# A change to a kernel

A Trainium2 kernel in Tile for eight cores. Each change is traced through the code before it is run; then its result is given, and at the end why.

## The inputs

From the reference program:

~~~python
kernel_name = 'mk_flamingo_gated_d1_seqx_r8_6c934b'
~~~

The reference program's inputs, by name, type and shape, before any split over the cores:

~~~text
x: bfloat16 [16, 128, 256]
ctx_2048: bfloat16 [16, 128, 256]
mask_Bx1x2048_fk1: bfloat16 [16, 1, 256]
g_xattn: bfloat16 [1]
g_ffn: bfloat16 [1]
L0_xattn_Wq: bfloat16 [128, 128]
L0_xattn_bq: bfloat16 [128]
L0_xattn_Wk: bfloat16 [128, 128]
L0_xattn_bk: bfloat16 [128]
L0_xattn_Wv: bfloat16 [128, 128]
L0_xattn_bv: bfloat16 [128]
L0_ffn_W_gate: bfloat16 [16, 256]
L0_ffn_W_qkv: bfloat16 [768, 256]
~~~

## The kernel

This version passes the check below.

~~~python
import math
from concourse import bass, mybir
from concourse.masks import make_identity
F32 = mybir.dt.float32
BF16 = mybir.dt.bfloat16
U32 = mybir.dt.uint32
ALU = mybir.AluOpType
ACTF = mybir.ActivationFunctionType
AX = mybir.AxisListType
ENG = mybir.EngineType
CORES = ("core_a", "core_b", "hbm")
def input_shard_spec():
    return {
        "x": (CORES, None, None),
        "ctx_2048": (CORES, None, None),
        "mask_Bx1x2048_fk1": (CORES, None, None),
    }
def kernel(tc, ins, outs):
    nc = tc.nc
    out = outs[0]
    x, ctx, msk = ins["x"], ins["ctx_2048"], ins["mask_Bx1x2048_fk1"]
    with (
        tc.sbuf_pool(name="const", bufs=1) as cp,
        tc.sbuf_pool(name="work", bufs=2) as wp,
        tc.sbuf_pool(name="probs", bufs=4) as pp,
        tc.psum_pool(name="ps_s", bufs=2) as ps_s,
        tc.psum_pool(name="ps_o", bufs=2) as ps_o,
        tc.psum_pool(name="ps_m", bufs=2) as ps_m,
    ):
        sched = tc.manual_schedule(engines={ENG.PE, ENG.Activation, ENG.DVE, ENG.Pool, ENG.SP})
        sched.__enter__()
        x_sb = cp.tile([128, 2, 256], BF16, name="x_sb")
        c_sb = cp.tile([128, 2, 256], BF16, name="c_sb")
        w3 = cp.tile([128, 3, 128], BF16, name="w3")
        wl = cp.tile([98, 256], BF16, name="wl")
        bvrow = cp.tile([1, 128], BF16, name="bvrow")
        cbf = cp.tile([128, 8], BF16, name="cbf")
        ident = cp.tile([128, 128], BF16, name="ident")
        def col(ap):
            return ap.rearrange("(p a) -> p a", a=1)
        with nc.allow_non_contiguous_dma(reason="columns"):
            nc.sync.dma_start(out=x_sb[:, 0, :], in_=x[0])
            nc.scalar.dma_start(out=w3[:, 1, :], in_=ins["L0_xattn_Wk"][:, :])
            nc.scalar.dma_start(out=c_sb[:, 0, :], in_=ctx[0])
            nc.sync.dma_start(out=w3[:, 0, :], in_=ins["L0_xattn_Wq"][:, :])
            nc.sync.dma_start(out=cbf[:, 0:1], in_=col(ins["L0_xattn_bk"][:]))
            nc.sync.dma_start(out=cbf[:, 1:2], in_=col(ins["L0_xattn_bq"][:]))
            nc.scalar.preload_act_table_set("natural_log_exp_and_others")
            nc.sync.dma_start(out=w3[:, 2, :], in_=ins["L0_xattn_Wv"][:, :])
            nc.sync.dma_start(out=cbf[:, 2:6], in_=msk[:, :, :].rearrange("b a (s p) -> p (b a s)", p=128))
            nc.sync.dma_start(out=bvrow[0:1], in_=ins["L0_xattn_bv"][:].rearrange("(a f) -> a f", a=1))
            nc.sync.dma_start(out=c_sb[:, 1, :], in_=ctx[1])
            nc.sync.dma_start(out=x_sb[:, 1, :], in_=x[1])
            nc.sync.dma_start(out=cbf[:, 6:7], in_=col(ins["g_xattn"][:]).to_broadcast([128, 1]))
            nc.sync.dma_start(out=cbf[:, 7:8], in_=col(ins["g_ffn"][:]).to_broadcast([128, 1]))
            pid = nc.sync.partition_id()
            for a in range(3):
                nc.sync.dma_start(out=wl[32 * a : 32 * a + 32, :],
                                  in_=ins["L0_ffn_W_qkv"][bass.ds(pid * 32 + 256 * a, 32), :])
            nc.sync.dma_start(out=wl[96:98, :], in_=ins["L0_ffn_W_gate"][bass.ds(pid * 2, 2), :])
        make_identity(nc, ident[:])
        pad = cp.tile([128, 128], BF16, name="pad")
        nc.vector.memset(pad[:], 0.0)
        spare = ps_m.tile([128, 128], F32, tag="m", name="spare")
        def warm_up(n):
            for _ in range(n):
                nc.tensor.matmul(spare[:], lhsT=pad[:], rhs=pad[:], start=True, stop=True)
        warm_up(22)
        ones = cp.tile([1, 128], BF16, name="ones")
        nc.vector.memset(ones[:], 1.0)
        eps = cp.tile([128, 1], F32, name="eps")
        nc.vector.memset(eps[:], 1e-5)
        half = cp.tile([128, 1], F32, name="half")
        nc.vector.memset(half[:], -0.5)
        mcol = cp.tile([128, 1], BF16, name="mcol")
        nc.vector.memset(mcol[:], 1.0 / 256)
        def band(name, width, n):
            groups = 128 // (width * n)
            sel = cp.tile([128, n, groups], F32, name=name + "_s")
            nc.gpsimd.memset(sel[:], 1.0)
            for base, cm in ((0, 1), (width - 1, -1)):
                nc.gpsimd.affine_select(
                    out=sel[:], in_=sel[:], compare_op=ALU.is_ge, fill=0.0, base=base,
                    pattern=[[-width * cm, n], [-width * n * cm, groups]], channel_multiplier=cm,
                )
            m = cp.tile([128, n], F32, name=name)
            nc.vector.tensor_reduce(out=m[:], in_=sel[:], axis=AX.X, op=ALU.add)
            return m
        jmask = band("jmask", 8, 4)
        gmask = band("gmask", 32, 4)
        vmask = band("vmask", 16, 2)
        neg = cp.tile([128, 128], BF16, name="neg")
        nc.gpsimd.memset(neg[:], 0.0)
        nc.gpsimd.affine_select(
            out=neg[:], in_=neg[:], compare_op=ALU.is_ge, fill=-1.0e30, base=0,
            pattern=[[1, 128]], channel_multiplier=-1,
        )
        iota16 = cp.tile([128, 16], F32, name="iota16")
        nc.gpsimd.iota(iota16[:], pattern=[[1, 16]], base=0, channel_multiplier=0,
                       allow_small_or_imprecise_dtypes=True)
        vsh = [cp.tile([128, 17], BF16, name=f"vsh{b}") for b in range(2)]
        for b in range(2):
            nc.gpsimd.memset(vsh[b][:], 1.0)
        xn = cp.tile([128, 2, 256], BF16, name="xn")
        qm = cp.tile([128, 4, 2, 256], BF16, name="qm")
        km = cp.tile([128, 4, 2, 256], BF16, name="km")
        vT = cp.tile([128, 2, 2, 16, 9], BF16, name="vT")
        w3T = cp.tile([128, 3, 128], BF16, name="w3T")
        cols = cp.tile([128, 8], F32, name="cols")
        qbias = cp.tile([128, 4], F32, name="qbias")
        kbias = cp.tile([128, 4], F32, name="kbias")
        gt = cp.tile([128, 2], F32, name="gt")
        tmg = cp.tile([128, 4], F32, name="tmg")
        xt_in = cp.tile([128, 2, 2, 128], BF16, name="xt_in")
        def bn(b):
            st = cp.tile([128, 6], F32, name=f"st{b}")
            mv = cp.tile([128, 2], F32, name=f"mv{b}")
            nc.vector.bn_stats(out=st[:], in_=x_sb[:, b, :])
            nc.vector.bn_aggr(out=mv[:], in_=st[:])
            return mv
        def normed(b, mv, rs):
            nc.vector.tensor_scalar(out=xn[:, b, :], in0=x_sb[:, b, :], scalar1=mv[:, 0:1], scalar2=rs[:],
                                    op0=ALU.subtract, op1=ALU.mult)
        mv0 = bn(0)
        ln0 = cp.tile([128, 1], F32, name="ln0")
        rs0 = cp.tile([128, 1], F32, name="rs0")
        nc.scalar.activation(out=ln0[:], in_=mv0[:, 1:2], func=ACTF.Ln, bias=eps[:])
        nc.scalar.activation(out=rs0[:], in_=ln0[:], func=ACTF.Exp, scale=-0.5)
        pw = ps_m.tile([128, 3, 128], BF16, tag="m", name="pw")
        nc.tensor.transpose(pw[:, 1, :], w3[:, 1, :], ident[:])
        nc.vector.tensor_copy(w3T[:, 1, :], pw[:, 1, :])
        nc.tensor.transpose(pw[:, 0, :], w3[:, 0, :], ident[:])
        nc.vector.tensor_copy(w3T[:, 0, :], pw[:, 0, :])
        warm_up(4)
        pk0 = ps_o.tile([128, 256], F32, tag="o", name="pk0")
        nc.tensor.matmul(pk0[:], lhsT=w3T[:, 1, :], rhs=c_sb[:, 0, :], start=True, stop=True)
        warm_up(3)
        normed(0, mv0, rs0)
        nc.vector.tensor_copy(cols[:, 0:2], cbf[:, 0:2])
        nc.vector.tensor_scalar(out=qbias[:], in0=gmask[:], scalar1=cols[:, 1:2], scalar2=None, op0=ALU.mult)
        nc.vector.tensor_scalar(out=kbias[:], in0=jmask[:], scalar1=cols[:, 0:1], scalar2=None, op0=ALU.mult)
        pq0 = ps_o.tile([128, 256], F32, tag="o", name="pq0")
        nc.tensor.matmul(pq0[:], lhsT=w3T[:, 0, :], rhs=xn[:, 0, :], start=True, stop=True)
        def mask_dve(out, ps, bias, mask):
            nc.vector.tensor_scalar(out=out, in0=ps, scalar1=bias, scalar2=mask, op0=ALU.add, op1=ALU.mult)
        mask_dve(km[:, 0, 0, :], pk0[:], cols[:, 0:1], jmask[:, 0:1])
        warm_up(10)
        nc.scalar.activation(out=qm[:, 1, 0, :], in_=pq0[:], func=ACTF.Identity, bias=qbias[:, 1:2], scale=gmask[:, 1:2])
        mask_dve(qm[:, 0, 0, :], pq0[:], cols[:, 1:2], gmask[:, 0:1])
        nc.scalar.activation(out=km[:, 1, 0, :], in_=pk0[:], func=ACTF.Identity, bias=kbias[:, 1:2], scale=jmask[:, 1:2])
        mask_dve(km[:, 2, 0, :], pk0[:], cols[:, 0:1], jmask[:, 2:3])
        mask_dve(km[:, 3, 0, :], pk0[:], cols[:, 0:1], jmask[:, 3:4])
        def late_queries():
            for g in (2, 3):
                mask_dve(qm[:, g, 0, :], pq0[:], cols[:, 1:2], gmask[:, g : g + 1])
        def v_weights():
            nc.tensor.transpose(pw[:, 2, :], w3[:, 2, :], ident[:])
            nc.vector.tensor_copy(w3T[:, 2, :], pw[:, 2, :])
            nc.vector.tensor_copy(cols[:, 2:8], cbf[:, 2:8])
        def v_project(b):
            pv = ps_m.tile([128, 2, 128], F32, tag="m", name="pv")
            for s in range(2):
                nc.tensor.matmul(pv[:, s, :], lhsT=c_sb[:, b, 128 * s : 128 * s + 128], rhs=w3T[:, 2, :],
                                 start=True, stop=False)
                nc.tensor.matmul(pv[:, s, :], lhsT=ones[0:1, 0:128], rhs=bvrow[0:1, :], start=False, stop=True)
            for s in range(2):
                mc = cols[:, 2 + 2 * b + s : 3 + 2 * b + s]
                nc.vector.tensor_scalar(out=vT[:, b, s, :, 0:8], in0=pv[:, s, :].rearrange("p (h d) -> p h d", d=8),
                                        scalar1=mc, scalar2=None, op0=ALU.mult)
                nc.gpsimd.tensor_copy(vT[:, b, s, :, 8], mc.to_broadcast([128, 16]))
        def gates():
            nc.scalar.activation(out=gt[:], in_=cols[:, 6:8], func=ACTF.Exp, scale=2.0)
            nc.vector.tensor_scalar(out=gt[:], in0=gt[:], scalar1=1.0, scalar2=None, op0=ALU.add)
            nc.vector.reciprocal(gt[:], gt[:])
            nc.vector.tensor_scalar(out=gt[:], in0=gt[:], scalar1=-2.0, scalar2=1.0, op0=ALU.mult, op1=ALU.add)
            nc.vector.tensor_scalar(out=tmg[:], in0=cols[:, 2:6], scalar1=gt[:, 0:1], scalar2=None, op0=ALU.mult)
        rs1 = cp.tile([128, 1], F32, name="rs1")
        def norm1():
            mv1 = bn(1)
            ve = cp.tile([128, 1], F32, name="ve")
            nc.vector.tensor_scalar(out=ve[:], in0=mv1[:, 1:2], scalar1=1e-5, scalar2=None, op0=ALU.add)
            nc.gpsimd.tensor_tensor(out=rs1[:], in0=ve[:], in1=half[:], op=ALU.pow)
            return mv1
        q1 = cp.tile([128, 256], BF16, name="q1")
        k1 = cp.tile([128, 256], BF16, name="k1")
        def keys1():
            pk = ps_m.tile([128, 256], F32, tag="m", name="pk1")
            nc.tensor.matmul(pk[:], lhsT=w3T[:, 1, :], rhs=c_sb[:, 1, :], start=True, stop=True)
            nc.vector.tensor_scalar(out=k1[:], in0=pk[:], scalar1=cols[:, 0:1], scalar2=None, op0=ALU.add)
            for j in range(4):
                nc.vector.tensor_scalar(out=km[:, j, 1, :], in0=k1[:], scalar1=jmask[:, j : j + 1], scalar2=None,
                                        op0=ALU.mult)
        def queries1():
            pq = ps_m.tile([128, 256], F32, tag="m", name="pq1")
            nc.tensor.matmul(pq[:], lhsT=w3T[:, 0, :], rhs=xn[:, 1, :], start=True, stop=True)
            nc.vector.tensor_scalar(out=q1[:], in0=pq[:], scalar1=cols[:, 1:2], scalar2=None, op0=ALU.add)
            for g in range(4):
                nc.vector.tensor_scalar(out=qm[:, g, 1, :], in0=q1[:], scalar1=gmask[:, g : g + 1], scalar2=None,
                                        op0=ALU.mult)
        def x_transposes():
            pt = ps_m.tile([128, 2, 2, 128], BF16, tag="m", name="ptx")
            for b in range(2):
                for ct in range(2):
                    nc.tensor.transpose(pt[:, b, ct, :], x_sb[:, b, 128 * ct : 128 * ct + 128], ident[:])
            nc.vector.tensor_copy(xt_in[:], pt[:])
        wpart = cp.tile([128, 2, 98], BF16, name="wpart")
        wall = cp.tile([128, 8, 2, 98], BF16, name="wall")
        ws = cp.tile([98, 1], F32, name="ws")
        wc = cp.tile([98, 256], BF16, name="wc")
        def fw_centre():
            nc.vector.tensor_reduce(out=ws[:], in_=wl[:], axis=AX.X, op=ALU.add)
            nc.vector.tensor_scalar(out=ws[:], in0=ws[:], scalar1=-1.0 / 256, scalar2=None, op0=ALU.mult)
            nc.vector.tensor_scalar(out=wc[:], in0=wl[:], scalar1=ws[:], scalar2=None, op0=ALU.add)
        def fw_transposes():
            pt = ps_m.tile([128, 2, 128], BF16, tag="m", name="pt")
            for ct in range(2):
                nc.tensor.transpose(pt[:, ct, 0:98], wc[:, 128 * ct : 128 * ct + 128], ident[0:98, 0:98])
            nc.vector.tensor_copy(wpart[:], pt[:, :, 0:98])
        def fw_gather():
            with tc.collective(replica_groups=[list(range(8))], shared_outs=[wall[:]], sems=1) as cc:
                (recv,) = cc.sems
                inc = cc.remote_dma_broadcast_einops(wall[:].rearrange("p r t f -> p r (t f)"),
                                                     wpart[:].rearrange("p t f -> p (t f)"),
                                                     remote_sem=recv, repeat="R p f -> S p R f")
                cc.wait_inc(recv, inc, acquire=[wall[:]])
        every = [cp.tile([128, 8, 256], BF16, name=f"every{b}") for b in range(2)]
        mine = [cp.tile([128, 256], BF16, name=f"mine{b}") for b in range(2)]
        class Box:
            pass
        units = []
        for b in range(2):
            for pr in range(2):
                for j in range(4):
                    u = Box()
                    u.b, u.pr, u.j = b, pr, j
                    units.append(u)
        po = {}
        at = [cp.tile([128, 2, 16, 8], BF16, name=f"at{b}") for b in range(2)]
        xT = [cp.tile([128, 2, 128], BF16, name=f"xT{b}") for b in range(2)]
        def scores(u):
            u.sc = ps_s.tile([128, 2, 512], F32, tag="s", name="sc")
            for s in range(2):
                for gi in range(2):
                    g = 2 * u.pr + gi
                    nc.tensor.matmul(u.sc[:, gi, 256 * s : 256 * s + 256], lhsT=km[:, u.j, u.b, 128 * s : 128 * s + 128],
                                     rhs=qm[:, g, u.b, :], start=True, stop=True)
        def expo(u):
            u.p = pp.tile([128, 2, 2, 256], BF16, tag="p", name="p")
            nc.scalar.activation(out=u.p[:].rearrange("p g s t -> p (g s t)"),
                                 in_=u.sc[:].rearrange("p g f -> p (g f)"),
                                 func=ACTF.Exp, scale=1.0 / math.sqrt(8.0))
        def values(u):
            if u.j == 0:
                po[u.b, u.pr] = ps_o.tile([128, 2, 8, 9], F32, tag="o", name="po")
            o = po[u.b, u.pr]
            for gi in range(2):
                hl = 4 * gi + u.j
                for tt in range(2):
                    for s in range(2):
                        nc.tensor.matmul(
                            o[:, tt, hl, :], lhsT=u.p[:, gi, s, 128 * tt : 128 * tt + 128],
                            rhs=vT[:, u.b, s, 8 * u.pr + hl, :], start=(s == 0), stop=(s == 1),
                        )
            if u.j == 3:
                rc = wp.tile([128, 2, 8], F32, tag="rc", name="rc")
                hs = slice(8 * u.pr, 8 * u.pr + 8)
                nc.vector.reciprocal(rc[:], o[:, :, :, 8])
                nc.vector.tensor_tensor(out=rc[:], in0=rc[:],
                                        in1=tmg[:, 2 * u.b : 2 * u.b + 2].unsqueeze(2).to_broadcast([128, 2, 8]), op=ALU.mult)
                nc.vector.tensor_tensor(out=at[u.b][:, :, hs, :], in0=o[:, :, :, 0:8],
                                        in1=rc[:].unsqueeze(3).to_broadcast([128, 2, 8, 8]), op=ALU.mult)
                cs = slice(64 * u.pr, 64 * u.pr + 64)
                nc.vector.tensor_tensor(out=xT[u.b][:, :, cs], in0=at[u.b][:, :, hs, :].rearrange("p t h d -> p t (h d)"),
                                        in1=xt_in[:, u.b, :, cs], op=ALU.add)
        ff = [Box(), Box()]
        def f_square(b):
            f = ff[b]
            f.sq = cp.tile([128, 2, 128], BF16, name=f"sq{b}")
            if b == 1:
                nc.scalar.activation(out=f.sq[:], in_=xT[b][:], func=ACTF.Square)
            else:
                nc.gpsimd.tensor_tensor(out=f.sq[:], in0=xT[b][:], in1=xT[b][:], op=ALU.mult)
        def f_gate(b):
            f = ff[b]
            sq = f.sq
            f.pg = ps_m.tile([128, 18], F32, tag="m", name="pg")
            for ct in range(2):
                nc.tensor.matmul(f.pg[:, 0:16], lhsT=xT[b][:, ct, :], rhs=wall[:, :, ct, 96:98], start=(ct == 0), stop=(ct == 1))
            f.pkv = ps_o.tile([128, 2, 16, 16], F32, tag="o", name="pkv")
            def kv(a):
                for ct in range(2):
                    nc.tensor.matmul(f.pkv[:, a].rearrange("p h d -> p (h d)"), lhsT=xT[b][:, ct, :],
                                     rhs=wall[:, :, ct, 32 + 32 * a : 64 + 32 * a], start=(ct == 0), stop=(ct == 1))
            kv(0)
            for ct in range(2):
                nc.tensor.matmul(f.pg[:, 16:17], lhsT=xT[b][:, ct, :], rhs=mcol[:], start=(ct == 0), stop=(ct == 1))
            for ct in range(2):
                nc.tensor.matmul(f.pg[:, 17:18], lhsT=sq[:, ct, :], rhs=mcol[:], start=(ct == 0), stop=(ct == 1))
            f.pq = ps_m.tile([128, 256], F32, tag="m", name="pqn")
            for ct in range(2):
                nc.tensor.matmul(f.pq[:], lhsT=xT[b][:, ct, :], rhs=wall[:, :, ct, 0:32].rearrange("p (g f) e -> p f g e", f=2), start=(ct == 0), stop=(ct == 1))
            kv(1)
        def f_pick(b):
            f = ff[b]
            m8 = cp.tile([128, 8], F32, name=f"m8{b}")
            nc.vector.max(out=m8[:], in_=f.pg[:, 0:16])
            i8 = cp.tile([128, 8], U32, name=f"i8{b}")
            nc.vector.max_index(out=i8[:], in_max=m8[:], in_values=f.pg[:, 0:16])
            f.ind = cp.tile([128, 16], BF16, name=f"ind{b}")
            nc.vector.tensor_scalar(out=f.ind[:], in0=iota16[:], scalar1=i8[:, 0:1], scalar2=None, op0=ALU.is_equal)
            st = cp.tile([128, 2], F32, name=f"s2{b}")
            nc.vector.tensor_copy(st[:], f.pg[:, 16:18])
            nv = cp.tile([128, 1], F32, name=f"nv{b}")
            nc.vector.scalar_tensor_tensor(out=nv[:], in0=st[:, 0:1], scalar=st[:, 0:1], in1=st[:, 1:2],
                                           op0=ALU.mult, op1=ALU.subtract)
            f.rs = cp.tile([128, 1], F32, name=f"rsf{b}")
            if b == 1:
                ln = cp.tile([128, 1], F32, name=f"lnf{b}")
                nc.scalar.activation(out=ln[:], in_=nv[:], func=ACTF.Ln, bias=eps[:], scale=-1.0)
                nc.scalar.activation(out=f.rs[:], in_=ln[:], func=ACTF.Exp, scale=-0.5)
            else:
                nc.vector.tensor_scalar(out=nv[:], in0=nv[:], scalar1=-1.0, scalar2=1e-5, op0=ALU.mult, op1=ALU.add)
                nc.gpsimd.tensor_tensor(out=f.rs[:], in0=nv[:], in1=half[:], op=ALU.pow)
            qn = cp.tile([128, 256], BF16, name=f"qn{b}")
            f.qn = qn
            if b == 1:
                nc.scalar.copy(qn[:], f.pq[:])
            indb = f.ind[:].unsqueeze(2).to_broadcast([128, 16, 16])
            f.indb = indb
            ksel = cp.tile([128, 16, 16], BF16, name=f"ksel{b}")
            ks = cp.tile([128, 16], BF16, name=f"ks{b}")
            nc.vector.tensor_tensor(out=ksel[:], in0=f.pkv[:, 0], in1=indb, op=ALU.mult)
            with nc.allow_low_precision(reason="one nonzero term"):
                nc.vector.tensor_reduce(out=ks[:], in_=ksel[:].rearrange("p h d -> p d h"), axis=AX.X, op=ALU.add)
            ksr = cp.tile([128, 8, 16], BF16, name=f"ksr{b}")
            nc.vector.tensor_copy(ksr[:], ks[:].unsqueeze(1).to_broadcast([128, 8, 16]))
            f.ksr = ksr
            if b == 0:
                nc.vector.tensor_copy(qn[:], f.pq[:])
            f.dr = cp.tile([128, 128], BF16, name=f"dr{b}")
            nc.vector.tensor_scalar(out=f.dr[:], in0=ident[:], scalar1=f.rs[:], scalar2=None, op0=ALU.mult)
            f.m8 = m8
        def f_keys(b):
            f = ff[b]
            pks = ps_m.tile([128, 128], BF16, tag="m", name="pks")
            nc.tensor.transpose(pks[:], f.ksr[:].rearrange("p r d -> p (r d)"), ident[:])
            f.ksT = cp.tile([128, 128], BF16, name=f"ksT{b}")
            nc.vector.tensor_copy(f.ksT[:], pks[:])
        def f_heads(b):
            f = ff[b]
            pqT = ps_m.tile([128, 2, 128], F32, tag="m", name="pqT")
            for hf in range(2):
                nc.tensor.matmul(pqT[:, hf, :], lhsT=f.qn[:, 128 * hf : 128 * hf + 128], rhs=f.dr[:], start=True, stop=True)
            f.qT = cp.tile([128, 2, 2, 128], BF16, name=f"qT{b}")
            for v in range(2):
                if b == 1 and v == 1:
                    nc.scalar.activation(out=f.qT[:, v], in_=pqT[:], func=ACTF.Copy, scale=vmask[:, v : v + 1])
                else:
                    nc.vector.tensor_scalar(out=f.qT[:, v], in0=pqT[:], scalar1=vmask[:, v : v + 1], scalar2=None,
                                            op0=ALU.mult)
            f.rs4 = cp.tile([128, 1], F32, name=f"rs4{b}")
            nc.vector.tensor_scalar(out=f.rs4[:], in0=f.rs[:], scalar1=0.25, scalar2=None, op0=ALU.mult)
            f.ng = cp.tile([128, 1], F32, name=f"ng{b}")
            nc.vector.tensor_scalar(out=f.ng[:], in0=f.m8[:, 0:1], scalar1=-1.0, scalar2=f.rs[:], op0=ALU.mult, op1=ALU.mult)
        def f_vsel(b):
            f = ff[b]
            vsel = cp.tile([128, 16, 16], F32, name=f"vsel{b}")
            f.vs = cp.tile([128, 16], F32, name=f"vs{b}")
            nc.vector.tensor_tensor(out=vsel[:], in0=f.pkv[:, 1], in1=f.indb, op=ALU.mult)
            nc.vector.tensor_reduce(out=f.vs[:], in_=vsel[:].rearrange("p h d -> p d h"), axis=AX.X, op=ALU.add)
        def f_share(b):
            f = ff[b]
            eg = cp.tile([128, 16], F32, name=f"eg{b}")
            se = cp.tile([128, 1], F32, name=f"se{b}")
            nc.scalar.activation(out=eg[:], in_=f.lg[:], func=ACTF.Exp, bias=f.ng[:], scale=f.rs[:], accum_out=se[:])
            t1 = cp.tile([128, 1], F32, name=f"t1{b}")
            nc.vector.reciprocal(t1[:], se[:])
            nc.vector.tensor_scalar(out=t1[:], in0=t1[:], scalar1=f.rs[:], scalar2=gt[:, 1:2], op0=ALU.mult, op1=ALU.mult)
            nc.vector.tensor_scalar(out=vsh[b][:, 0:16], in0=f.vs[:], scalar1=t1[:], scalar2=None, op0=ALU.mult)
        def f_save(b):
            f = ff[b]
            f.lg = cp.tile([128, 16], F32, name=f"lgs{b}")
            nc.vector.tensor_copy(f.lg[:], f.pg[:, 0:16])
        def f_residual(b):
            f = ff[b]
            px = ps_m.tile([128, 256], F32, tag="m", name="px")
            for tt in range(2):
                nc.tensor.matmul(px[:, 128 * tt : 128 * tt + 128], lhsT=at[b][:, tt].rearrange("p h d -> p (h d)"),
                                 rhs=ident[:], start=True, stop=True)
            f.x1 = cp.tile([128, 256], F32, name=f"x1{b}")
            nc.vector.tensor_tensor(out=f.x1[:], in0=px[:], in1=x_sb[:, b, :], op=ALU.add)
        def f_scores(b, u):
            f = ff[b]
            f.sc = ps_s.tile([128, 2, 512], F32, tag="s", name="sf")
            for gi in range(2):
                nc.tensor.matmul(f.sc[:, gi, :], lhsT=ident[:],
                                 rhs=neg[:].unsqueeze(1).to_broadcast([128, 4, 128]), start=True, stop=True)
            for v in range(2):
                for gi in range(2):
                    g = 2 * u + gi
                    nc.tensor.matmul(f.sc[:, gi, 256 * v : 256 * v + 256],
                                     lhsT=f.ksT[32 * g : 32 * g + 32, :],
                                     rhs=f.qT[32 * g : 32 * g + 32, v].rearrange("p a q -> p (a q)"),
                                     start=False, stop=True, skip_group_check=True)
            return f.sc
        def f_exp(b, sc):
            f = ff[b]
            p = pp.tile([128, 2, 2, 2, 128], BF16, tag="p", name="pf")
            nc.scalar.activation(out=p[:].rearrange("p g v a q -> p (g v a q)"),
                                 in_=sc[:].rearrange("p g f -> p (g f)"), func=ACTF.Exp, scale=f.rs4[:])
            return p
        def f_values(b, u, p):
            f = ff[b]
            py = ps_o.tile([128, 8, 17], F32, tag="o", name="py")
            for gi in range(2):
                for hf in range(2):
                    for v in range(2):
                        hl = 4 * gi + 2 * hf + v
                        nc.tensor.matmul(py[:, hl, :], lhsT=p[:, gi, v, hf, :], rhs=vsh[b][:], start=True, stop=True)
            ry = wp.tile([128, 8], F32, tag="ry", name="ry")
            nc.vector.reciprocal(ry[:], py[:, :, 16])
            y = wp.tile([128, 8, 16], F32, tag="y", name="y")
            nc.vector.tensor_tensor(out=y[:], in0=py[:, :, 0:16], in1=ry[:].unsqueeze(2).to_broadcast([128, 8, 16]),
                                    op=ALU.mult)
            cs = slice(128 * u, 128 * u + 128)
            nc.vector.tensor_tensor(out=mine[b][:, cs], in0=f.x1[:, cs], in1=y[:].rearrange("p h d -> p (h d)"), op=ALU.add)
        def gather(b):
            with tc.collective(replica_groups=[list(range(8))], shared_outs=[every[b][:]], sems=1) as cc:
                (recv,) = cc.sems
                inc = cc.remote_dma_broadcast_einops(every[b][:], mine[b][:], remote_sem=recv, repeat="R p f -> S p R f")
                cc.wait_inc(recv, inc, acquire=[every[b][:]])
            nc.sync.dma_start(out=out[:, :, :].rearrange("(r k) p f -> k p r f", k=2)[b], in_=every[b][:])
        box = Box()
        def do_norm1():
            box.mv1 = norm1()
        after = {
            0: [v_weights, late_queries, do_norm1],
            1: [lambda: v_project(0)],
            2: [lambda: normed(1, box.mv1, rs1), x_transposes],
            3: [keys1, gates],
            4: [queries1, fw_centre],
            5: [fw_transposes, fw_gather],
            6: [lambda: v_project(1)],
            8: [lambda: f_square(0)],
            9: [lambda: f_gate(0)],
            10: [lambda: f_save(0), lambda: f_pick(0)],
            11: [lambda: f_keys(0), lambda: f_vsel(0)],
            12: [lambda: f_heads(0)],
            13: [lambda: f_residual(0)],
        }
        n, done = len(units), 0
        scores(units[0])
        for i in range(n):
            if i + 1 < n:
                scores(units[i + 1])
            expo(units[i])
            while done < i - (1 if i > 5 else 2) + 1:
                values(units[done])
                done += 1
            for fn in after.get(i, ()):
                fn()
        s00 = f_scores(0, 0)
        p00 = f_exp(0, s00)
        values(units[n - 1])
        f_square(1)
        f_gate(1)
        s01 = f_scores(0, 1)
        f_share(0)
        f_save(1)
        f_pick(1)
        f_keys(1)
        f_heads(1)
        p01 = f_exp(0, s01)
        s10 = f_scores(1, 0)
        p10 = f_exp(1, s10)
        s11 = f_scores(1, 1)
        f_vsel(1)
        f_share(1)
        f_values(0, 0, p00)
        f_values(0, 1, p01)
        p11 = f_exp(1, s11)
        f_residual(1)
        f_values(1, 0, p10)
        f_values(1, 1, p11)
        sched.__exit__(None, None, None)
        gather(0)
        gather(1)
~~~

## The check

Each version is built for the chip and then run in the instruction-level simulator with its race detector on. The run must end, and the outputs must be finite and agree with the reference within bounds. A version can fail by a data race, a semaphore race, a deadlock, NaN or inf, wrong values, a read of memory that it has not written, or a refusal by the build. The simulator fills memory that was never written with NaN and refuses most reads of bytes that still belong to an earlier tile. Tile gives a tile its slot at its first write; tiles of one tag take their slots in the order in which the code first writes them, while other ready work may be reordered; a deadlock over slots is found when the kernel is built.

## Change 1, to the kernel above

~~~diff
--- before.py
+++ after.py
@@ -437,16 +437,16 @@
             0: [v_weights, late_queries, do_norm1],
             1: [lambda: v_project(0)],
             2: [lambda: normed(1, box.mv1, rs1), x_transposes],
-            3: [keys1, gates],
-            4: [queries1, fw_centre],
-            5: [fw_transposes, fw_gather],
-            6: [lambda: v_project(1)],
+            3: [keys1],
+            4: [gates, queries1, fw_centre],
+            6: [fw_transposes, fw_gather],
+            7: [lambda: v_project(1)],
             8: [lambda: f_square(0)],
             9: [lambda: f_gate(0)],
             10: [lambda: f_save(0), lambda: f_pick(0)],
             11: [lambda: f_keys(0), lambda: f_vsel(0)],
-            12: [lambda: f_heads(0)],
-            13: [lambda: f_residual(0)],
+            13: [lambda: f_heads(0)],
+            14: [lambda: f_residual(0)],
         }
         n, done = len(units), 0
         scores(units[0])
@@ -459,9 +459,9 @@
                 done += 1
             for fn in after.get(i, ()):
                 fn()
+        values(units[n - 1])
         s00 = f_scores(0, 0)
         p00 = f_exp(0, s00)
-        values(units[n - 1])
         f_square(1)
         f_gate(1)
         s01 = f_scores(0, 1)
~~~

### Trace

1. The diff, hunk by hunk.
   - Hunk 1, trips 3 and 4: `gates` moves from after `keys1` to the head of trip 4; touches `gt`, `tmg`, `cols`.
   - Hunk 1, trips 5 to 7: `fw_transposes, fw_gather` move from 5 to 6 (tag "m" tile `pt`, `wpart`, `wall`, `recv`); `v_project(1)` moves from 6 to 7 (tag "m" tile `pv`, `vT[:, 1]`).
   - Hunk 1, trips 12 to 14: `f_heads(0)` moves to 13 (`pqT`, `qT`, `rs4`, `ng`), `f_residual(0)` to 14 (`px`, `x1`).
   - Hunk 2: `values(units[n - 1])` moves ahead of `f_scores(0, 0)` and `f_exp(0, s00)`; tags "o", "s", "p".

2. The trips of `while done < i - (1 if i > 5 else 2) + 1`. At i=0 the bound is -1, at i=1 it is 0, so nothing runs. i=2 runs values 0, i=3 values 1, i=4 values 2, i=5 values 3. At i=6 the bound is 6: values 4 and 5. i=7 runs 6, i=8 runs 7, i=9 runs 8, i=13 runs 12, i=15 runs 14. Unit 15 remains for after the loop.

3. Does any reader of `tmg` now precede its write? The first is in `if u.j == 3:`, for unit 3, issued at i=5. `gates` is issued at the end of trip 4. Its own inputs, `cols[:, 2:8]`, come from `v_weights` in trip 0. `gt[:, 1:2]` is read in `f_share`, after the loop. The margin is one trip, and it holds.

4. Does `v_project(1)` still precede the first read of `vT[:, 1]`? Unit 8 is the first with b=1, and values 8 runs at i=9; the write is in trip 7. Its inputs `c_sb[:, 1, :]`, `w3T[:, 2, :]` and `cols[:, 4:6]` were all written by trip 0 or earlier. Closed by the count in step 2.

5. Batch 1 scores: `scores(units[8])` is issued at i=7. `keys1` remains in trip 3 and `queries1` in trip 4, so `km[:, :, 1]` and `qm[:, :, 1]` are complete in program order. `gates` coming before `queries1` only delays it.

6. Is `wall` filled before use? `fw_centre` in trip 4 writes `wc`; trip 6 writes `wpart`, then the broadcast, then `cc.wait_inc(recv, inc, acquire=[wall[:]])`. The first reader is `f_gate(0)` in trip 9. Nothing local writes `wall`, and the collective still has its single `recv`. Every core executes the same order, so no core waits for a send that another places behind a dependent of its own wait. The Pool copies in `v_project(1)` follow the gather as formerly, and `f_square(0)` in trip 8 follows them.

7. Tag "m", two slots, in first-write order: `spare`, `pw`, `pv`0, `ptx`, `pk1`, `pq1`, `pt`, `pv`1, `pg`0, `pqn`0, `pks`0, `pqT`0, `px`0, `pg`1, `pqn`1, `pks`1, `pqT`1, `px`1. Could a tile need a slot whose holder has a later reader? `pv`1 in trip 7 replaces `pq1`, read in trip 4. `pg`0 replaces `pt`, read in trip 6; `pqn`0 replaces `pv`1, read in trip 7. `pks`0 (11) follows `pg`0's last reads in trip 10. `pqT`0 (13) follows the `qn` copy in 10. `px`0 (14) replaces `pks`0, read in 11; `pg`1 replaces `pqT`0, read in 13; `pqn`1 replaces `px`0, read in 14. Every release comes earlier in program order; no cycle.

8. Tag "o": `pk0`, `pq0`, po00 (i=2), po01 (i=6), po10 (i=9), `pkv`0 (trip 9), po11 (i=13), `pkv`1, then `py`. `pkv`0 replaces po01, finished by values 7. `pkv`1 replaces po10, finished by values 11. The first `py` replaces po11, finished by the moved values 15; the second replaces `pkv`1, read by `f_vsel(1)` before `f_values(0, 0, p00)`.

9. Does moving values 15 ahead starve a slot? Its operand is `units[15].p`, written by `expo` at i=15. `s00` takes the "s" slot of unit 14, already read by its `expo`; `s01` takes unit 15's. `p00`, the 17th tile of four "p" slots, takes unit 12's, consumed at i=13. `f_square(1)` reads `xT[1]`, still after values 15.

10. `f_heads(0)` in trip 13 reads `qn`, `dr`, `rs`, `m8` from trip 10. Its `qT` and `rs4` first serve `f_scores(0, 0)` and `f_exp(0, s00)` after the loop; `ng` serves `f_share(0)`. `f_residual(0)` reads `at[0]`, complete at i=8, and `x1` serves `f_values(0, ...)`. `f_scores` itself retains its bias matmul with `start=True` in each bank; the Trainium skill's PSUM rules say that this clears the bank's bits, and values 15 writes other banks.

11. No new operands, tiles or sizes appear, so legality and space are unaltered. The riskiest shift is `gates`, one trip before `tmg` is read; values 3 at i=5 closes it. The forecast is a pass.

Verdict before the run: it passes the check (chance of passing: 95 in 100).

### Result

The version passed the check.

## Why change 1 passed

A near version read memory that it had not written, or went out of bounds:

~~~text
concourse.bass_interp.WorkerFailure: Worker process crashed during simulation: 1 (exit code 1), 2 (exit code 1), 3 (exit code 1), 4 (exit code 1), 5 (exit code 1), 6 (exit code 1), 7 (exit code 1), 8 (exit code 1)
Worker 1 raised RuntimeError: Attempt to read data for sbuf tensor tmg_216 (id: 37) accessed memory that's uninitialized
(The other workers' errors are in this exception's `raised`, and on stderr.)
~~~

From that version to this one:

~~~diff
--- before.py
+++ after.py
@@ -439,6 +439,5 @@
             2: [lambda: normed(1, box.mv1, rs1), x_transposes],
             3: [keys1],
-            4: [queries1, fw_centre],
-            5: [gates],
+            4: [gates, queries1, fw_centre],
             6: [fw_transposes, fw_gather],
             7: [lambda: v_project(1)],
~~~

The fragile place is `gates`, the only writer of `tmg`. The first read is in `values`, under `if u.j == 3:`, through `tmg[:, 2 * u.b : 2 * u.b + 2]`. The loop bound `i - (1 if i > 5 else 2) + 1` is 4 at i=5, so unit 3, the first with j equal to 3, is drained in trip 5. Within a trip the `while` loop runs before `for fn in after.get(i, ()):`.

In the near version `5: [gates]` therefore comes after that read in the code. The dependency is then a read before a write, and waits cannot supply a value that the program writes later. The message names the tensor: `tmg_216`, uninitialized memory. The message names no instruction, but the read in `values` of unit 3 is the only read of `tmg` that the code places before `5: [gates]`: unit 7, the next with j equal to 3, is drained in trip 8.

Here `4: [gates, queries1, fw_centre]` writes `tmg` at the end of trip 4, before unit 3 is drained. Trip 4 itself drains only unit 2, which does not read `tmg`. The inputs `cols[:, 2:8]` come from `v_weights` in trip 0.

The deciding rule, that the writer must precede the reader in code order, follows from the code and fits the message. The other moves keep their order too: `vT[:, 1]` is written in trip 7 and read in trip 9, and `wall` is gathered in trip 6 and read in trip 9.

On a chip. No chip run of this version is shown, and a pass in the simulator leaves that open.

The trace in hindsight. The forecast was right. Step 3 decided it, using the drain count of step 2: `gates` runs first among the helpers that close trip 4, and unit 3 is drained in trip 5. The near version's message confirms that this one-trip margin is real. The slot orders for tags "m", "s" and "p" in steps 7 and 9 recount correctly, including unit 12's "p" slot for `p00`. The pass settles that the moved `values(units[n - 1])` causes no slot deadlock. No step rested on left-out lines.

To carry over. When a helper is moved between trips of a software-pipelined loop, count from the loop bound the trip in which its result is first read. Also check whether the reader runs before or after the helper list within that trip.
